# A change to a kernel

A Trainium2 kernel in raw Bass. Each change is traced through the code before it is run; then its result is given, and at the end why.

## The inputs

From the reference program:

~~~python
kernel_name = 'mk_adaln_d2_jaxref_r4_1f09a2'
~~~

The reference program's inputs, by name, type and shape:

~~~text
L0_attn_x: float32 [8, 512, 256]
L0_attn_W_ret: float32 [256, 256]
L0_attn_b_ret: float32 [256]
L0_attn_ln1_scale: float32 [256]
L0_attn_ln1_bias: float32 [256]
L0_attn_W1: float32 [256, 1024]
L0_attn_b1: float32 [1024]
L0_attn_W2: float32 [1024, 256]
L0_attn_b2: float32 [256]
L0_attn_ln2_scale: float32 [256]
L0_attn_ln2_bias: float32 [256]
L0_ffn_gate_w: float32 [256, 8]
L0_ffn_w1: float32 [8, 256, 128]
L0_ffn_b1: float32 [8, 128]
L0_ffn_w2: float32 [8, 128, 256]
L0_ffn_b2: float32 [8, 256]
L0_c: float32 [8, 256]
L0_wmod: float32 [256, 1536]
L1_attn_q_w: float32 [256, 256]
L1_attn_q_b: float32 [256]
L1_attn_k_w: float32 [256, 256]
L1_attn_k_b: float32 [256]
L1_attn_v_w: float32 [256, 256]
L1_attn_v_b: float32 [256]
L1_attn_o_w: float32 [256, 256]
L1_attn_o_b: float32 [256]
L1_attn_qn_scale: float32 [256]
L1_attn_kn_scale: float32 [256]
L1_ffn_sg_w: float32 [512, 256]
L1_ffn_su_w: float32 [512, 256]
L1_ffn_sd_w: float32 [256, 512]
L1_ffn_router_w: float32 [8, 256]
L1_ffn_routing_bias: float32 [8]
L1_ffn_wg: float32 [8, 512, 256]
L1_ffn_wu: float32 [8, 512, 256]
L1_ffn_wd: float32 [8, 256, 512]
L1_c: float32 [8, 256]
L1_wmod: float32 [256, 1536]
~~~

## The kernel

This version passes the check below. Parts that the changes do not touch are left out, as marked.

~~~python
from contextlib import ExitStack
import concourse.bass as bass
from concourse import mybir
F32 = mybir.dt.float32
F32R = mybir.dt.float32r
BF16 = mybir.dt.bfloat16
F16 = mybir.dt.float16
ALU = mybir.AluOpType
ACT = mybir.ActivationFunctionType
AX = mybir.AxisListType.X
P = 128
B, S, D = 8, 512, 256
NT = S // P
KC = D // P
F0 = 1024
MC = F0 // P
E = 8
F1 = 512
IC = F1 // P
H, HD = 16, 16
SA, CA, SB, CB = range(4)
MOD_CHUNK = (0, 1, 3, 4)
GA, GB = 2, 5
LN_EPS, RMS_EPS, SUM_EPS = 1e-5, 1e-8, 1e-8
SIG_SCALE = 2.0 ** 14
HEAD, REST = 0, 1
# ... lines 27 to 30 left out
        last = pe.matmul(out, left(i), right(j), start=n == 0, stop=n == len(steps) - 1)
    return last
class Core:
    def __init__(self, nc, ctx):
        self.nc, self.ctx, self.part_sems = nc, ctx, None
        self.x = self.sb("x", [P, B, NT, D])
# ... lines 37 to 43 stand in the diff
        self.neg_half = self.sb("neg_half", [P, B * NT])
        self.gates_dram = nc.dram_tensor("gates", [2, 2, B, D], F32, kind="Internal").ap()
        self.x_first, self.x_rest = self.sem("x_first"), self.sem("x_rest")
        self.constants = self.sem("constants")
        self.start = self.sem("start")
        self.passed = self.sem("passed")
    def sb(self, name, shape, dt=F32, ctx=None):
        return (ctx or self.ctx).enter_context(self.nc.sbuf_tensor(name, shape, dt))
    def sem(self, name):
        sem = self.nc.alloc_semaphore(name)
        if self.part_sems is not None:
            self.part_sems.append(sem)
        return sem
    def begin_part(self):
        self.part_sems = []
    def end_part(self):
        self.nc.clear_and_free_semaphores(self.part_sems)
        self.nc.all_engine_barrier()
# ... lines 62 to 68 stand in the diff
        silu_c = c.sb("silu_c", [P, 2, KC, B], ctx=ctx)
# ... lines 70 to 82 left out
        rows_done, rows_stored = c.sem("rows_done"), c.sem("rows_stored")
        heads_split, rests_split, ones_set = c.sem("heads_split"), c.sem("rests_split"), c.sem("ones_set")
        weights = ((raw_ret, w_ret), (raw_in, w_in), (raw_out, w_out))
        with nc.Block() as block:
            @block.sync
            def _(sp):
                sp.dma_start(cT[:], a["cT"]).then_inc(cond_loaded, 16)
                for l in range(2):
                    sp.dma_start(wmod[:, l], a[f"L{l}_wmod"].rearrange("(k p) n -> p k n", p=P)).then_inc(wmod_loaded, 16)
                x_in = a["L0_attn_x"].rearrange("b (t p) d -> p b t d", p=P)
                sp.dma_start(c.x[:, 0], x_in[:, 0]).then_inc(c.x_first, 16)
# ... lines 94 to 99 stand in the diff
                sp.dma_start(c.gates_dram.rearrange("l k b d -> b l k d"), gate_rows[:]).then_inc(rows_stored, 16)
                sp.wait_ge(rows_stored, 16)
                sp.dma_start(c.gate[:], c.gates_dram[0, 0].unsqueeze(0).broadcast_to([P, B, D])).then_inc(c.constants, 16)
            @block.gpsimd
            def _(pool):
                pool.memset(c.neg_half[:], -0.5).then_inc(c.start, 1)
                pool.memset(ones[:], 1.0).then_inc(ones_set, 1)
                pool.wait_ge(ones_set, 1)
                pool.affine_select(out=c.ident[:], in_=ones[:], compare_op=ALU.is_equal, fill=0.0, base=0,
                                   pattern=[[-1, P]], channel_multiplier=1).then_inc(ones_set, 1)
            @block.scalar
            def _(act):
                act.wait_ge(cond_loaded, 16)
                nc.scalar.activation(silu_c[:], cT[:], ACT.Silu).then_inc(silu_done, 1)
                for n, (raw, split) in enumerate(weights):
                    act.wait_ge(raw_loaded[n], 16)
                    nc.scalar.activation(split[:, HEAD], raw[:], ACT.Copy).then_inc(heads_split, 1)
            @block.tensor
            def _(pe):
                pe.wait_ge(silu_done, 1)
                pe.wait_ge(wmod_loaded, 32)
                for l in range(2):
                    for kind, chunk in enumerate(MOD_CHUNK):
                        for m in range(KC):
                            at = (kind * KC + m) * B
                            col = chunk * D + m * P
                            for k in range(KC):
                                last = nc.tensor.matmul(mod_ps[:, l, at:at + B], wmod[:, l, k, col:col + P],
                                                        silu_c[:, l, k, :], start=k == 0, stop=k == KC - 1)
                    last.then_inc(mod_done, 1)
                    for n, chunk in enumerate((GA, GB)):
                        for k in range(KC):
                            last = nc.tensor.matmul(gate_ps[0:B, l, n * D:(n + 1) * D], silu_c[:, l, k, :],
                                                    wmod[:, l, k, chunk * D:(chunk + 1) * D],
                                                    start=k == 0, stop=k == KC - 1)
# ... lines 135 to 140 stand in the diff
                rows = gate_rows[:].rearrange("b l k d -> b (l k d)")
                nc.vector.tensor_scalar(sign, g, 0.0, 2.0, ALU.is_ge, ALU.mult).then_inc(sign_done, 1)
                dve.wait_ge(sign_done, 1)
                nc.vector.tensor_scalar(sign, sign, -1.0, None, ALU.add).then_inc(sign_done, 1)
                dve.wait_ge(sign_done, 2)
                nc.vector.tensor_tensor(rows, g, sign, ALU.mult).then_inc(size_done, 1)
                dve.wait_ge(size_done, 1)
                nc.vector.scalar_tensor_tensor(out=rows, in0=rows, scalar=0.25, in1=sign, op0=ALU.max,
                                               op1=ALU.mult).then_inc(rows_done, 1)
                dve.wait_ge(mod_done, 2)
                for l in range(2):
                    m = mod_ps[:, l, 0:4 * KC * B].rearrange("p (i k b) -> p i k b", i=4, k=KC)
# ... lines 153 to 162 stand in the diff
        self.stats = c.sb(name + "_stats", [P, NT, 6], ctx=ctx)
        self.moments = c.sb(name + "_moments", [P, NT, 2], ctx=ctx)
        self.eps = eps
        self.shifted = c.sb(name + "_shifted", [P, NT], ctx=ctx)
        self.inv_std = c.sb(name + "_inv_std", [P, NT], ctx=ctx)
        self.stats_done, self.moments_done = c.sem(name + "_stats_done"), c.sem(name + "_moments_done")
        self.shifted_done, self.inv_done = c.sem(name + "_shifted_done"), c.sem(name + "_inv_done")
# ... lines 170 to 179 left out
    def invert(self, pool, b):
        pool.wait_ge(self.moments_done, b + 1)
        self.nc.gpsimd.tensor_tensor(self.shifted[:], self.moments[:, :, 1], self.eps, ALU.add).then_inc(
            self.shifted_done, 1)
        pool.wait_ge(self.shifted_done, b + 1)
        self.nc.gpsimd.tensor_tensor(self.inv_std[:], self.shifted[:], self.c.neg_half[:, 0:NT], ALU.pow).then_inc(
            self.inv_done, 1)
# ... lines 187 to 192 left out
def transposes(pe, c, to, tiles):
    for k in range(KC):
        for t in range(NT):
            last = pe.transpose(to[:, k, t * P:(t + 1) * P], tiles[:, t, k * P:(k + 1) * P], c.ident[:])
# ... lines 197 to 210 stand in the diff
        norm_x, norm_1 = Norm(c, ctx, "norm_x", eps[:]), Norm(c, ctx, "norm_1", eps[:])
        norm_2, norm_next = Norm(c, ctx, "norm_2", eps[:]), Norm(c, ctx, "norm_next", eps[:])
        xn, xn_next = sb("xn", [P, NT, D]), sb("xn_next", [P, NT, D])
        h, h_next = sb("h", [P, KC, S]), sb("h_next", [P, KC, S])
# ... lines 215 to 217 left out
        g = sb("g", [P, G_BUFS, S])
        hidden = sb("hidden", [P, 2, MC, S], F32R)
        gate_scale, gate_bias, y_scaled = sb("gate_scale", [P, D]), sb("gate_bias", [P, D]), sb("y_scaled", [P, NT, D])
        tp_ps = c.psum("tp_ps", 2, ctx)
# ... lines 222 to 228 stand in the diff
        h1_done, h1_split, in_done, g_done = c.sem("h1_done"), c.sem("h1_split"), c.sem("in_done"), c.sem("g_done")
        hidden_split, out_done = c.sem("hidden_split"), c.sem("out_done")
        gate_rows_done, x_biased, scaled_done, x_done = (c.sem("gate_rows_done"), c.sem("x_biased"),
                                                         c.sem("scaled_done"), c.sem("x_done"))
# ... lines 233 to 251 stand in the diff
                pool.memset(half[:], 0.5)
                pool.memset(ident_wide[:].bitcast(F32), 0.0)
                pool.memset(ones[:].bitcast(F32), 1.0)
                pool.memset(b_out_row[:].bitcast(F32), 0.0).then_inc(tables_set, 1)
                pool.wait_ge(tables_set, 1)
                for k in range(KC):
                    last = nc.gpsimd.tensor_copy(ident_wide[:, k, k * P:(k + 1) * P], c.ident[:])
                last.then_inc(tables_set, 1)
                pool.wait_ge(tables_loaded, N_TABLES)
                def keep_hT(b):
                    pool.wait_ge(c.start, 1)
                    pool.wait_ge(next_h_done, b + 1)
                    nc.gpsimd.tensor_copy(c.hT[:, :, b, :], h_next[:]).then_inc(hT_kept, 1)
                def rest_h0(b):
                    pool.wait_ge(h0_done, b + 1)
                    nc.gpsimd.tensor_tensor(h0_parts[:, REST], h[:], h0_parts[:, HEAD].bitcast(F32),
                                            ALU.subtract).then_inc(h0_split, 1)
# ... lines 269 to 302 left out
            def _(pe):
# ... lines 304 to 459 left out
            def _(dve):
# ... lines 461 to 571 left out
                update_x(B - 1)
# ... lines 573 to 609 stand in the diff
            if lo < hi:
                nc.vector.tensor_tensor(better[:, :, lo:hi, f], value[:, :, f:f + 1].broadcast_to([P, B * NT, hi - lo]),
                                        value[:, :, lo:hi], op)
    dve.drain()
    nc.vector.tensor_reduce(count, better[:, :, :, :], AX, ALU.add)
    dve.drain()
    nc.vector.tensor_scalar(coef, count, 2.0, None, ALU.is_lt)
    dve.drain()
    nc.vector.tensor_tensor(chosen, coef, value, ALU.mult)
# ... lines 619 to 625 stand in the diff
        peak, total, inv_total = (c.sb("gate_" + n, [P, N], ctx=ctx) for n in ("peak", "total", "inv_total"))
        shifted, power, gates, count, chosen = (c.sb("gate_" + n, [P, N, E], ctx=ctx)
# ... lines 628 to 647 stand in the diff
                dve.wait_ge(power_done, 1)
                nc.vector.tensor_reduce(total[:], power[:], AX, ALU.add)
                dve.drain()
                nc.vector.reciprocal(inv_total[:], total[:])
# ... lines 652 to 660 stand in the diff
            return c.sb("e0_" + name, shape, dt, ctx)
        b_up, b_down, ones, eps = sb("b_up", [P, E]), sb("b_down", [E, D]), sb("ones", [P, 1]), sb("eps", [P, NT])
        norm = Norm(c, ctx, "e0_norm", eps[:])
        h_parts, coef = sb("h_parts", [P, 2, KC, S], F32R), sb("coef", [P, NT, E])
        coefT, acc, y = sb("coefT", [E, S]), sb("acc", [P, NT, D]), sb("y", [P, NT, D])
        g, hidden = sb("g", [P, 2, S]), sb("hidden", [P, 2, 2, S], F32R)
        xn, squares = sb("xn", [P, NT, D]), sb("squares", [P, KC, S])
        tp_ps = c.psum("e0_tp_ps", 2, ctx)
# ... lines 669 to 681 stand in the diff
            def _(pool):
                def take_coef(b):
                    if not (isinstance(b, int) and b == 0):
# ... lines 685 to 698 stand in the diff
                    if e == 0:
                        pe.wait_ge(h_split, b + 1)
                    if e >= 2 or not (isinstance(b, int) and b == 0):
                        pe.wait_ge(g_done, E * b + e - 1)
# ... lines 703 to 705 left out
                def down(b, e):
                    pe.wait_ge(hidden_split, E * b + e + 1)
# ... lines 708 to 762 left out
            def _(act):
# ... lines 764 to 786 left out
                def modulate(b, k):
                    act.wait_ge(c.start, 1)
                    act.wait_ge(xT_done, b + 1)
                    shift, scale = c.mod[:, 1, SA, k, bass.ds(b, 1)], c.mod[:, 1, CA, k, bass.ds(b, 1)]
# ... lines 791 to 814 left out
            def _(dve):
# ... lines 816 to 839 left out
                def update_x(b):
                    dve.wait_ge(c.start, 1)
                    dve.wait_ge(y_done, b + 1)
                    nc.vector.tensor_tensor(c.x[:, b], c.x[:, b], y[:], ALU.add).then_inc(x_done, 1)
                def moments(b):
                    dve.wait_ge(c.start, 1)
                    dve.wait_ge(x_done, b + 1)
                    norm.gather(lambda t: c.x[:, b, t, :])
                    norm.aggregate(dve, b)
                def normalise(b):
                    norm.apply(dve, b, xn, lambda t: c.x[:, b, t, :], xn_done)
# ... lines 851 to 857 stand in the diff
                    for e in range(E):
# ... lines 859 to 866 left out
                dve.wait_ge(c.constants, 32)
# ... lines 868 to 876 left out
def attention_part(c, a, w_qk, w_v, w_o):
# ... lines 878 to 880 left out
    with ExitStack() as ctx:
        def sb(name, shape, dt=F32):
# ... lines 883 to 891 stand in the diff
        qkT = sb("qkT", [P, 2, PAIRS, S], F32R)
# ... lines 893 to 901 left out
        o_parts = sb("o_parts", [P, 2, KC, S], F32R)
        rows, gate_bias = sb("rows", [P, NT, D]), sb("gate_bias", [P, D])
# ... lines 904 to 915 stand in the diff
        N_TABLES = 16 * 6
# ... lines 917 to 920 left out
        with nc.Block() as block:
            @block.sync
            def _(sp):
                for name, to, n in (("qk_bias", qk_bias, 2 * D), ("L1_attn_v_b", v_bias, D), ("L1_attn_o_b", o_bias, D)):
                    sp.dma_start(to[:], a[name].unsqueeze(0).broadcast_to([P, n])).then_inc(tables_loaded, 16)
                sp.dma_start(cos[:], a["cos"]).then_inc(tables_loaded, 16)
                sp.dma_start(sin[:], a["sin"]).then_inc(tables_loaded, 16)
                sp.dma_start(router_w[:], a["router_w"].rearrange("(k p) e -> p k e", p=P)).then_inc(tables_loaded, 16)
                sp.dma_start(c.gate[:], c.gates_dram[1, 0].unsqueeze(0).broadcast_to([P, B, D])).then_inc(c.constants, 16)
            @block.gpsimd
            def _(pool):
# ... lines 932 to 970 left out
                def iteration(b, after):
# ... lines 972 to 984 left out
                    norm.invert(pool, b)
                    if after is not None:
# ... lines 987 to 995 stand in the diff
                for t in range(NT):
# ... lines 997 to 1005 left out
            def _(pe):
# ... lines 1007 to 1130 left out
            def _(act):
# ... lines 1132 to 1166 left out
                def modulate(b):
                    act.wait_ge(c.start, 1)
                    act.wait_ge(xT_done, b + 1)
                    for k in range(KC):
                        last = nc.scalar.activation(h[:, k, :], o_ps[:, k, :], ACT.Identity,
                                                    bias=c.mod[:, 1, SB, k, bass.ds(b, 1)],
                                                    scale=c.mod[:, 1, CB, k, bass.ds(b, 1)])
# ... lines 1174 to 1199 left out
            def _(dve):
                def rest_of_h(b):
                    dve.wait_ge(head_done, b + 1)
                    nc.vector.tensor_tensor(h_parts[:, REST], c.hT[:, :, b, :], h_parts[:, HEAD].bitcast(F32),
                                            ALU.subtract).then_inc(h_split, 1)
                def rotate(b, t):
                    dve.wait_ge(c.start, 1)
# ... lines 1207 to 1213 stand in the diff
                    to = turned[:, buf, :].rearrange("p (h d two) -> p h d two", two=2, d=HD // 2)
# ... lines 1215 to 1230 left out
                def rests(b, t):
                    dve.wait_ge(qk_head_done, NT * b + t + 1)
                    src = rotated[:, t % 2, :].rearrange("p (i h d) -> p i h d", i=2, d=HD)
                    to, of = by_head(t).bitcast(F32R), by_head(t)
# ... lines 1235 to 1245 left out
                def sum_parts(b, pair):
# ... lines 1247 to 1256 left out
                    to = rows[:, :, 2 * pair * HD:(2 * pair + 2) * HD].rearrange("p t (n d) -> p n t d", n=2)
# ... lines 1258 to 1300 left out
                def iteration(b, after):
# ... lines 1302 to 1328 left out
                    normalise(b)
# ... lines 1330 to 1338 stand in the diff
                keep_values(0, 0)
# ... lines 1340 to 1343 left out
                    rests(0, t)
# ... lines 1345 to 1380 stand in the diff
    CHUNK = (2 * KC * F1 + IC * D) // B
    with ExitStack() as ctx:
        def sb(name, shape, dt=F32):
# ... lines 1384 to 1390 stand in the diff
        down_ps = c.psum("e1_down_ps", NT, ctx)
        (raw_loaded, w_head_done, w_split, h_head_done, h_split, gate_done, up_done, silu_done, gu_done, hidden_head_done,
         hidden_split, down_done, acc_done, y_done, x_done, stored) = (
# ... lines 1394 to 1399 stand in the diff
            at = (2 * k + which) * F1 + i * P
            return weights(buf, part)[:, at:at + P]
        def down_rows(buf, part, i):
            at = 2 * KC * F1 + i * D
            return weights(buf, part)[:, at:at + D]
# ... lines 1405 to 1411 stand in the diff
                view = out.rearrange("b (t p) d -> b p t d", p=P)
                with sp.Fori(0, B) as b:
# ... lines 1414 to 1419 stand in the diff
                    pe.wait_ge(w_split, chunks)
                    pe.wait_ge(h_split, n + 1)
# ... lines 1422 to 1428 left out
                    pe.wait_ge(acc_done, n + 1)
# ... lines 1430 to 1444 left out
            def _(act):
# ... lines 1446 to 1449 left out
                def step(n, b, buf, after, more_weights):
                    def silu_of(i):
                        act.wait_ge(gate_done, IC * n + i + 1)
                        nc.scalar.activation(silu[:, i % 2, :], gate_ps[:, i % 2, :], ACT.Silu).then_inc(silu_done, 1)
                    silu_of(0)
                    act.wait_ge(acc_done, n + 1)
                    for i in range(IC):
# ... lines 1457 to 1459 left out
                        nc.scalar.activation(hidden[:, HEAD, i, :], gu[:, i % 2, :], ACT.Copy).then_inc(hidden_head_done, 1)
                    if after is not None:
                        act.wait_ge(up_done, IC * (n + 1))
# ... lines 1463 to 1468 stand in the diff
                head_of_h(0)
                with act.Fori(0, E // 2) as q:
# ... lines 1471 to 1479 left out
            def _(dve):
# ... lines 1481 to 1488 left out
                def step(n, b, buf, after, more_weights):
# ... lines 1490 to 1509 left out
                    dve.wait_ge(down_done, n + 1)
# ... lines 1511 to 1514 left out
                    last.then_inc(acc_done, 1)
                def finish(b):
                    dve.wait_ge(acc_done, b + E * B + 2)
                    nc.vector.tensor_tensor(acc[:, b], acc[:, b], c.gate[:, b, :].unsqueeze(1).broadcast_to([P, NT, D]),
# ... lines 1519 to 1529 stand in the diff
                dve.wait_ge(c.constants, 64)
                with dve.Fori(0, E // 2) as q:
# ... lines 1532 to 1540 left out
def program(nc, a, out):
    with ExitStack() as ctx:
        c = Core(nc, ctx)
        with ExitStack() as weights:
# ... lines 1545 to 1572 stand in the diff
    return np.ascontiguousarray(v.reshape(-1, P).T)
def layout(i):
    import numpy as np
    o = {"cT": np.ascontiguousarray(np.stack([i[f"L{l}_c"].T.reshape(KC, P, B).transpose(1, 0, 2) for l in range(2)], 1))}
    for name, of in (("b_ret", "L0_attn_b_ret"), ("ln1_scale", "L0_attn_ln1_scale"), ("ln1_bias", "L0_attn_ln1_bias"),
                     ("b_in", "L0_attn_b1"), ("e0_b_up", "L0_ffn_b1"), ("qn_scale", "L1_attn_qn_scale"),
                     ("kn_scale", "L1_attn_kn_scale")):
# ... lines 1580 to 1584 left out
    for name, of in (("wqT", "L1_attn_q_w"), ("wkT", "L1_attn_k_w"), ("wvT", "L1_attn_v_w"), ("woT", "L1_attn_o_w"),
                     ("router_w", "L1_ffn_router_w")):
# ... lines 1587 to 1589 left out
    experts = []
    for gate, up, down in [tuple(i["L1_ffn_" + n] for n in ("sg_w", "su_w", "sd_w"))] + [
            tuple(i["L1_ffn_" + n][e] for n in ("wg", "wu", "wd")) for e in range(E)]:
# ... lines 1593 to 1615 left out
~~~

## The check

Each version is built for the chip and then run in the instruction-level simulator with its race detector on. The run must end, and the outputs must be finite and agree with the reference within bounds. A version can fail by a data race, a semaphore race, a deadlock, NaN or inf, wrong values, a read of memory that it has not written, or a refusal by the build. The simulator fills memory that was never written with NaN and refuses most reads of bytes that still belong to an earlier tile.

## Change 1, to the kernel above

~~~diff
--- before.py
+++ after.py
@@ -37,7 +37,8 @@
         self.hT = self.sb("hT", [P, KC, B, S])
         self.logits = self.sb("logits", [P, B, NT, E])
         self.coef = self.sb("coef", [P, B, NT, E])
-        self.square_sum = self.sb("square_sum", [P, B, NT])
+        self.mean_square = self.sb("mean_square", [P, B, NT])
+        self.inv_rms = self.sb("inv_rms", [P, B, NT])
         self.mod = self.sb("mod", [P, 2, 4, KC, B])
         self.gate = self.sb("gate", [P, B, D])
         self.ident = self.sb("ident", [P, P])
@@ -62,7 +63,7 @@
         self.part_sems = None
     def psum(self, name, n, ctx):
         return ctx.enter_context(self.nc.psum_tensor(name, [P, n, 512], F32))
-def modulation_and_weights(c, a, w_ret, w_in, w_out):
+def modulation_and_weights(c, a, tables, w_ret, w_in, w_out):
     nc = c.nc
     with ExitStack() as ctx:
         cT = c.sb("cT", [P, 2, KC, B], ctx=ctx)
@@ -94,6 +95,7 @@
                 sp.dma_start(raw_ret[:], a["L0_attn_W_ret"].rearrange("(k p) n -> p k n", p=P)).then_inc(raw_loaded[0], 16)
                 sp.dma_start(raw_in[:], a["L0_attn_W1"].rearrange("(k p) n -> p k n", p=P)).then_inc(raw_loaded[1], 16)
                 sp.dma_start(raw_out[:], a["L0_attn_W2"].rearrange("(k p) n -> p k n", p=P)).then_inc(raw_loaded[2], 16)
+                tables.load(sp, a)
                 for b in range(1, B):
                     sp.dma_start(c.x[:, b], x_in[:, b]).then_inc(c.x_rest, 16)
                 sp.wait_ge(rows_done, 1)
@@ -135,6 +137,10 @@
                     last.then_inc(gates_done, 1)
             @block.vector
             def _(dve):
+                for n, (raw, split) in enumerate(weights):
+                    dve.wait_ge(heads_split, n + 1)
+                    nc.vector.tensor_tensor(split[:, REST], raw[:], split[:, HEAD].bitcast(F32),
+                                            ALU.subtract).then_inc(rests_split, 1)
                 dve.wait_ge(gates_done, 2)
                 g = gate_ps[0:B, :, :].rearrange("b l n -> b (l n)")
                 sign = gate_sign[:].rearrange("b l k d -> b (l k d)")
@@ -153,10 +159,21 @@
                     for i in range(4):
                         nc.vector.tensor_scalar(c.mod[:, l, i], m[:, i], 1.0 if i in (CA, CB) else 0.0, None,
                                                 ALU.add).then_inc(mod_scales, 1)
-                for n, (raw, split) in enumerate(weights):
-                    dve.wait_ge(heads_split, n + 1)
-                    nc.vector.tensor_tensor(split[:, REST], raw[:], split[:, HEAD].bitcast(F32),
-                                            ALU.subtract).then_inc(rests_split, 1)
+class RetentionTables:
+    def __init__(self, c, ctx):
+        self.b_ret, self.ln1_scale, self.ln1_bias = (c.sb(n, [P, KC], ctx=ctx) for n in ("b_ret", "ln1_scale", "ln1_bias"))
+        self.b_in, self.gate_w = c.sb("b_in", [P, MC], ctx=ctx), c.sb("gate_w", [P, KC, E], ctx=ctx)
+        self.ln2_scale, self.ln2_bias = c.sb("ln2_scale", [P, D], ctx=ctx), c.sb("ln2_bias", [P, D], ctx=ctx)
+        self.b_out = c.sb("b_out", [1, D], ctx=ctx)
+        self.loaded = c.sem("tables_loaded")
+        self.LOADS = 8
+    def load(self, sp, a):
+        for name in ("b_ret", "ln1_scale", "ln1_bias", "b_in"):
+            sp.dma_start(vars(self)[name][:], a[name]).then_inc(self.loaded, 16)
+        for name in ("ln2_scale", "ln2_bias"):
+            sp.dma_start(vars(self)[name][:], a["L0_attn_" + name].unsqueeze(0).broadcast_to([P, D])).then_inc(self.loaded, 16)
+        sp.dma_start(self.b_out[:], a["L0_attn_b2"].unsqueeze(0)).then_inc(self.loaded, 16)
+        sp.dma_start(self.gate_w[:], a["L0_ffn_gate_w"].rearrange("(k p) e -> p k e", p=P)).then_inc(self.loaded, 16)
 class Norm:
     def __init__(self, c, ctx, name, eps):
         self.c, self.nc = c, c.nc
@@ -197,14 +214,14 @@
     return last
 def rows_of(ps, t):
     return ps[:, t // 2, (t % 2) * D:(t % 2 + 1) * D]
-def retention_part(c, a, w_ret, w_in, w_out):
+def retention_part(c, tables, w_ret, w_in, w_out):
     nc = c.nc
     with ExitStack() as ctx:
         def sb(name, shape, dt=F32):
             return c.sb(name, shape, dt, ctx)
-        b_ret, ln1_scale, ln1_bias = sb("b_ret", [P, KC]), sb("ln1_scale", [P, KC]), sb("ln1_bias", [P, KC])
-        b_in, gate_w = sb("b_in", [P, MC]), sb("gate_w", [P, KC, E])
-        ln2_scale, ln2_bias, b_out = sb("ln2_scale", [P, D]), sb("ln2_bias", [P, D]), sb("b_out", [1, D])
+        b_ret, ln1_scale, ln1_bias, b_in, gate_w = (tables.b_ret, tables.ln1_scale, tables.ln1_bias, tables.b_in,
+                                                    tables.gate_w)
+        ln2_scale, ln2_bias, b_out = tables.ln2_scale, tables.ln2_bias, tables.b_out
         half, eps = sb("half", [P, S]), sb("ln_eps", [P, NT])
         ident_wide = sb("ident_wide", [P, KC, D], F32R)
         ones, b_out_row = sb("ones", [P, P], F32R), sb("b_out_row", [P, D], F32R)
@@ -222,7 +239,7 @@
         ret_ps = c.psum("ret_ps", 2, ctx)
         in_ps = c.psum("in_ps", 2, ctx)
         out_ps = c.psum("out_ps", 2, ctx)
-        tables_loaded, tables_set, b_out_head = c.sem("tables_loaded"), c.sem("tables_set"), c.sem("b_out_head")
+        tables_loaded, tables_set, b_out_head = tables.loaded, c.sem("tables_set"), c.sem("b_out_head")
         xn_done, xT_done, h0_done, h0_split = c.sem("xn_done"), c.sem("xT_done"), c.sem("h0_done"), c.sem("h0_split")
         ret_done, sig_done, average_done = c.sem("ret_done"), c.sem("sig_done"), c.sem("average_done")
         sum_done, sumT_done, n1_done, n1T_done = c.sem("sum_done"), c.sem("sumT_done"), c.sem("n1_done"), c.sem("n1T_done")
@@ -233,19 +250,9 @@
         next_done, nextT_done = c.sem("next_done"), c.sem("nextT_done")
         next_h_done, hT_kept = c.sem("next_h_done"), c.sem("hT_kept")
         logits_done, logits_kept, sums_read = c.sem("logits_done"), c.sem("logits_kept"), c.sem("sums_read")
-        COLUMNS = (("b_ret", b_ret), ("ln1_scale", ln1_scale), ("ln1_bias", ln1_bias), ("b_in", b_in))
-        ROWS = (("L0_attn_ln2_scale", ln2_scale), ("L0_attn_ln2_bias", ln2_bias))
-        N_TABLES = 16 * (len(COLUMNS) + len(ROWS) + 2)
+        N_TABLES = 16 * tables.LOADS
         SET_BY_POOL = 2
         with nc.Block() as block:
-            @block.sync
-            def _(sp):
-                for name, to in COLUMNS:
-                    sp.dma_start(to[:], a[name]).then_inc(tables_loaded, 16)
-                for name, to in ROWS:
-                    sp.dma_start(to[:], a[name].unsqueeze(0).broadcast_to([P, D])).then_inc(tables_loaded, 16)
-                sp.dma_start(b_out[:], a["L0_attn_b2"].unsqueeze(0)).then_inc(tables_loaded, 16)
-                sp.dma_start(gate_w[:], a["L0_ffn_gate_w"].rearrange("(k p) e -> p k e", p=P)).then_inc(tables_loaded, 16)
             @block.gpsimd
             def _(pool):
                 pool.memset(eps[:], LN_EPS)
@@ -573,37 +580,31 @@
                 moments_next(B - 1)
                 normalise_next(B - 1)
                 keep_logits(B - 1)
-def split_weights(c, name, weights):
+def weight_splitter(c, ctx, name, weights):
     nc = c.nc
-    with ExitStack() as ctx:
-        raw = [c.sb(f"{name}_raw_{n}", [P, split.shape[2], split.shape[3]], ctx=ctx) for n, (_, split, _) in enumerate(weights)]
-        scales = [c.sb(f"{name}_scale_{n}", [P, split.shape[2]], ctx=ctx) for n, (_, split, _) in enumerate(weights)]
-        loaded = [c.sem(f"{name}_loaded_{n}") for n in range(len(weights))]
-        scaled, heads_done, rests_done = c.sem(name + "_scaled"), c.sem(name + "_heads"), c.sem(name + "_rests")
-        with nc.Block() as block:
-            @block.sync
-            def _(sp):
-                for n, (view, split, scale) in enumerate(weights):
-                    if scale is not None:
-                        sp.dma_start(scales[n][:], scale).then_inc(loaded[n], 16)
-                    sp.dma_start(raw[n][:], view).then_inc(loaded[n], 16)
-            @block.vector
-            def _(dve):
-                for n, (view, split, scale) in enumerate(weights):
-                    dve.wait_ge(loaded[n], 16 if scale is None else 32)
-                    for k in range(split.shape[2]):
-                        last = nc.vector.tensor_scalar(raw[n][:, k, :], raw[n][:, k, :],
-                                                       1.0 if scale is None else scales[n][:, k:k + 1], None, ALU.mult)
-                    last.then_inc(scaled, 1)
-                for n, (view, split, scale) in enumerate(weights):
-                    dve.wait_ge(heads_done, n + 1)
-                    nc.vector.tensor_tensor(split[:, REST], raw[n][:], split[:, HEAD].bitcast(F32),
-                                            ALU.subtract).then_inc(rests_done, 1)
-            @block.scalar
-            def _(act):
-                for n, (view, split, scale) in enumerate(weights):
-                    act.wait_ge(scaled, n + 1)
-                    nc.scalar.activation(split[:, HEAD], raw[n][:], ACT.Copy).then_inc(heads_done, 1)
+    raw = [c.sb(f"{name}_raw_{n}", [P, split.shape[2], split.shape[3]], ctx=ctx) for n, (_, split, _) in enumerate(weights)]
+    scales = [c.sb(f"{name}_scale_{n}", [P, split.shape[2]], ctx=ctx) for n, (_, split, _) in enumerate(weights)]
+    loaded = [c.sem(f"{name}_loaded_{n}") for n in range(len(weights))]
+    scaled, head_done, rest_done = c.sem(name + "_scaled"), c.sem(name + "_head_done"), c.sem(name + "_rest_done")
+    def load(sp):
+        for n, (view, split, scale) in enumerate(weights):
+            if scale is not None:
+                sp.dma_start(scales[n][:], scale).then_inc(loaded[n], 16)
+            sp.dma_start(raw[n][:], view).then_inc(loaded[n], 16)
+    def split(pool):
+        n_scaled = 0
+        for n, (view, to, scale) in enumerate(weights):
+            pool.wait_ge(loaded[n], 16 if scale is None else 32)
+            if scale is not None:
+                for k in range(to.shape[2]):
+                    nc.gpsimd.tensor_scalar(raw[n][:, k, :], raw[n][:, k, :], scales[n][:, k:k + 1], 1.0, ALU.mult,
+                                            ALU.mult).then_inc(scaled, 1)
+                    n_scaled += 1
+                pool.wait_ge(scaled, n_scaled)
+            nc.gpsimd.tensor_copy(to[:, HEAD], raw[n][:]).then_inc(head_done, 1)
+            pool.wait_ge(head_done, n + 1)
+            nc.gpsimd.tensor_tensor(to[:, REST], raw[n][:], to[:, HEAD].bitcast(F32), ALU.subtract).then_inc(rest_done, 1)
+    return load, split
 def choose(nc, dve, value, better, count, chosen, weight_sum, coef):
     for f in range(E):
         for lo, hi, op in ((0, f, ALU.is_gt), (f + 1, E, ALU.is_ge)):
@@ -619,7 +620,7 @@
     dve.drain()
     nc.vector.tensor_reduce(weight_sum, chosen, AX, ALU.add)
     dve.drain()
-def softmax_router(c):
+def softmax_router(c, a, w_up, w_down):
     nc = c.nc
     N = B * NT
     with ExitStack() as ctx:
@@ -628,20 +629,36 @@
                                                 for n in ("shifted", "power", "values", "count", "chosen"))
         weight_sum, better = c.sb("gate_weight_sum", [P, N], ctx=ctx), c.sb("gate_better", [P, N, E, E], ctx=ctx)
         shifted_done, power_done = c.sem("gate_shifted_done"), c.sem("gate_power_done")
+        better_zeroed = c.sem("gate_better_zeroed")
+        raw_up, raw_down = c.sb("raw_up", [P, E * KC, P], ctx=ctx), c.sb("raw_down", [P, E, D], ctx=ctx)
+        up_loaded, down_loaded = c.sem("raw_up_loaded"), c.sem("raw_down_loaded")
+        heads_done, rests_done = c.sem("e0_w_heads"), c.sem("e0_w_rests")
         logits, coef = c.logits[:].rearrange("p b t e -> p (b t) e"), c.coef[:].rearrange("p b t e -> p (b t) e")
         def spread(v):
             return v[:].unsqueeze(2).broadcast_to([P, N, E])
         with nc.Block() as block:
             @block.sync
             def _(sp):
+                sp.dma_start(raw_up[:], a["L0_ffn_w1"].rearrange("e (k p) n -> p (e k) n", p=P)).then_inc(up_loaded, 16)
+                sp.dma_start(raw_down[:], a["L0_ffn_w2"].rearrange("e p n -> p e n")).then_inc(down_loaded, 16)
                 sp.dma_start(c.gate[:], c.gates_dram[0, 1].unsqueeze(0).broadcast_to([P, B, D])).then_inc(c.constants, 16)
             @block.scalar
             def _(act):
                 act.wait_ge(shifted_done, 1)
                 nc.scalar.activation(power[:], shifted[:], ACT.Exp).then_inc(power_done, 1)
+                act.wait_ge(up_loaded, 16)
+                nc.scalar.activation(w_up[:, HEAD], raw_up[:], ACT.Identity).then_inc(heads_done, 1)
+                act.wait_ge(down_loaded, 16)
+                nc.scalar.activation(w_down[:, HEAD], raw_down[:], ACT.Identity).then_inc(heads_done, 1)
+            @block.gpsimd
+            def _(pool):
+                pool.memset(better[:], 0.0).then_inc(better_zeroed, 1)
+                for n, (raw, split) in enumerate(((raw_up, w_up), (raw_down, w_down))):
+                    pool.wait_ge(heads_done, n + 1)
+                    nc.gpsimd.tensor_tensor(split[:, REST], raw[:], split[:, HEAD].bitcast(F32),
+                                            ALU.subtract).then_inc(rests_done, 1)
             @block.vector
             def _(dve):
-                nc.vector.memset(better[:], 0.0)
                 nc.vector.tensor_reduce(peak[:], logits, AX, ALU.max)
                 dve.drain()
                 nc.vector.tensor_tensor(shifted[:], logits, spread(peak), ALU.subtract).then_inc(shifted_done, 1)
@@ -652,9 +669,10 @@
                 dve.drain()
                 nc.vector.tensor_tensor(gates[:], power[:], spread(inv_total), ALU.mult)
                 dve.drain()
+                dve.wait_ge(better_zeroed, 1)
                 choose(nc, dve, gates[:], better, count[:], chosen[:], weight_sum[:], coef)
                 nc.vector.tensor_tensor(coef, coef, spread(weight_sum), ALU.mult)
-def gelu_experts_part(c, a, w_up, w_down):
+def gelu_experts_part(c, a, w_up, w_down, load_next_weights, next_weights):
     nc = c.nc
     with ExitStack() as ctx:
         def sb(name, shape, dt=F32):
@@ -669,13 +687,14 @@
         up_ps = c.psum("e0_up_ps", 2, ctx)
         down_ps = [c.psum(f"e0_down_ps_{n}", 2, ctx) for n in range(2)]
         (tables_loaded, tables_set, head_done, h_split, coef_done, coefT_done, coefT_kept, bias_done, acc_set, up_done,
-         g_done, hidden_split, down_done, acc_done, y_done, x_done, xn_done, xT_done, next_done, squares_done, kept) = (
+         g_done, hidden_split, down_done, acc_done, y_done, x_done, xn_done, xT_done, next_done, squares_done, kept, rms_done) = (
             c.sem("e0_" + n) for n in
             ("tables_loaded tables_set head_done h_split coef_done coefT_done coefT_kept bias_done acc_set up_done "
-             "g_done hidden_split down_done acc_done y_done x_done xn_done xT_done next_done squares_done kept").split())
+             "g_done hidden_split down_done acc_done y_done x_done xn_done xT_done next_done squares_done kept rms_done").split())
         with nc.Block() as block:
             @block.sync
             def _(sp):
+                load_next_weights(sp)
                 sp.dma_start(b_up[:], a["e0_b_up"]).then_inc(tables_loaded, 16)
                 sp.dma_start(b_down[:], a["L0_ffn_b2"]).then_inc(tables_loaded, 16)
             @block.gpsimd
@@ -685,14 +704,25 @@
                         pool.wait_ge(c.start, 1)
                         pool.wait_ge(coefT_done, b)
                     nc.gpsimd.tensor_copy(coef[:], c.coef[:, b]).then_inc(coef_done, 1)
+                def invert_rms(b):
+                    pool.wait_ge(c.start, 1)
+                    pool.wait_ge(kept, b + 1)
+                    nc.gpsimd.tensor_tensor(c.inv_rms[:, b], c.mean_square[:, b], c.neg_half[:, 0:NT], ALU.pow
+                                            ).then_inc(rms_done, 1)
                 pool.memset(ones[:], 1.0)
                 pool.memset(eps[:], LN_EPS).then_inc(tables_set, 1)
                 pool.wait_ge(tables_set, 1)
                 take_coef(0)
-                with pool.Fori(0, B - 1) as b:
+                next_weights(pool)
+                take_coef(1)
+                norm.invert(pool, 0)
+                with pool.Fori(1, B - 1) as b:
                     take_coef(b + 1)
+                    invert_rms(b - 1)
                     norm.invert(pool, b)
+                invert_rms(B - 2)
                 norm.invert(pool, B - 1)
+                invert_rms(B - 1)
             @block.tensor
             def _(pe):
                 def up(b, e):
@@ -851,7 +881,8 @@
                 def keep_sums(b):
                     dve.wait_ge(c.start, 1)
                     dve.wait_ge(squares_done, b + 1)
-                    nc.vector.tensor_copy(c.square_sum[:, b], tp_ps[:, 0, 0:NT]).then_inc(kept, 1)
+                    nc.vector.tensor_scalar(c.mean_square[:, b], tp_ps[:, 0, 0:NT], 1.0 / D, RMS_EPS, ALU.mult,
+                                            ALU.add).then_inc(kept, 1)
                 TAIL = {0: update_x, 1: moments, 2: normalise, 6: keep_sums}
                 def iteration(b, first=False, final=False):
                     rest_hidden(b, 0)
@@ -883,9 +914,8 @@
             return c.sb("at_" + name, shape, dt, ctx)
         qk_bias, v_bias, o_bias = sb("qk_bias", [P, 2 * D]), sb("v_bias", [P, D]), sb("o_bias", [P, D])
         cos, sin, router_w = sb("cos", [P, NT, HD]), sb("sin", [P, NT, HD]), sb("router_w", [P, KC, E])
-        eps, rms_eps = sb("eps", [P, NT]), sb("rms_eps", [P, B * NT])
+        eps = sb("eps", [P, NT])
         norm = Norm(c, ctx, "at_norm", eps[:])
-        mean_square, inv_rms = sb("mean_square", [P, B * NT]), sb("inv_rms", [P, B, NT])
         h_parts = sb("h_parts", [P, 2, KC, S], F32R)
         qk, turned, rotated = sb("qk", [P, 2, 2 * D]), sb("turned", [P, 2, 2 * D]), sb("rotated", [P, 2, 2 * D])
         wide = sb("wide", [P, 2, 4 * S])
@@ -904,12 +934,12 @@
         a_ps = c.psum("at_a_ps", 2, ctx)
         sc_ps = c.psum("at_sc_ps", 4, ctx)
         o_ps = c.psum("at_o_ps", 2, ctx)
-        (tables_loaded, tables_set, ms_done, inv_rms_done, head_done, h_split, qk_done, v_done, qk_scaled, v_kept,
+        (tables_loaded, tables_set, head_done, h_split, qk_done, v_done, qk_scaled, v_kept,
          cos_done, rot_done, sin_done, qk_head_done, qk_split, qkT_done, qkT_kept, v1_done, v_split, score_done, sig_done, sig_head_done,
          sig_split, av_done, sum_done, inv_done, heads_done, oT_done, o_head_done, o_split, proj_done, gated,
          x_biased, x_done, xn_done, xT_done, next_done, hT_kept, logits_done, logits_kept, gb_done) = (
             c.sem("at_" + n) for n in
-            ("tables_loaded tables_set ms_done inv_rms_done head_done h_split qk_done v_done qk_scaled v_kept "
+            ("tables_loaded tables_set head_done h_split qk_done v_done qk_scaled v_kept "
              "cos_done rot_done sin_done qk_head_done qk_split qkT_done qkT_kept v1_done v_split score_done sig_done sig_head_done "
              "sig_split av_done sum_done inv_done heads_done oT_done o_head_done o_split proj_done gated "
              "x_biased x_done xn_done xT_done next_done hT_kept logits_done logits_kept gb_done").split())
@@ -987,9 +1017,6 @@
                         keep_v_part(after, 2)
                 pool.memset(eps[:], LN_EPS)
                 pool.memset(v_parts[:, :, :, VW - 1], 1.0).then_inc(tables_set, 1)
-                pool.wait_ge(ms_done, 1)
-                nc.gpsimd.tensor_tensor(inv_rms[:].rearrange("p b t -> p (b t)"), mean_square[:], c.neg_half[:],
-                                        ALU.pow).then_inc(inv_rms_done, 1)
                 pool.wait_ge(tables_loaded, N_TABLES)
                 pool.wait_ge(c.constants, 48)
                 pool.wait_ge(tables_set, 1)
@@ -1207,7 +1234,7 @@
                     dve.wait_ge(qk_done, NT * b + t + 1)
                     buf = t % 2
                     nc.vector.scalar_tensor_tensor(out=qk[:, buf, :], in0=a_ps[:, buf, :],
-                                                   scalar=inv_rms[:, b, t:t + 1], in1=qk_bias[:], op0=ALU.mult,
+                                                   scalar=c.inv_rms[:, b, t:t + 1], in1=qk_bias[:], op0=ALU.mult,
                                                    op1=ALU.add).then_inc(qk_scaled, 1)
                     dve.wait_ge(qk_scaled, NT * b + t + 1)
                     src = qk[:, buf, :].rearrange("p (h d two) -> p h d two", two=2, d=HD // 2)
@@ -1330,9 +1357,6 @@
                     keep_hT(b)
                     keep_logits(b)
                     dve.wait_ge(hT_kept, b + 1)
-                nc.vector.tensor_scalar(mean_square[:], c.square_sum[:].rearrange("p b t -> p (b t)"), 1.0 / D, RMS_EPS,
-                                        ALU.mult, ALU.add).then_inc(ms_done, 1)
-                dve.wait_ge(inv_rms_done, 1)
                 dve.wait_ge(tables_loaded, N_TABLES)
                 dve.wait_ge(c.constants, 48)
                 rest_of_h(0)
@@ -1345,36 +1369,6 @@
                 with dve.Fori(0, B - 1) as b:
                     iteration(b, b + 1)
                 iteration(B - 1, None)
-def sigmoid_router(c, a):
-    nc = c.nc
-    N = B * NT
-    with ExitStack() as ctx:
-        weight_sum, inv_sum = c.sb("route_weight_sum", [P, N], ctx=ctx), c.sb("route_inv_sum", [P, N], ctx=ctx)
-        biased, probs, count, chosen = (c.sb("route_" + n, [P, N, E], ctx=ctx)
-                                        for n in ("biased", "probs", "count", "chosen"))
-        bias, better = c.sb("route_bias", [P, E], ctx=ctx), c.sb("route_better", [P, N, E, E], ctx=ctx)
-        bias_loaded, biased_done, probs_done = c.sem("route_bias_loaded"), c.sem("route_biased_done"), c.sem("route_probs_done")
-        logits, coef = c.logits[:].rearrange("p b t e -> p (b t) e"), c.coef[:].rearrange("p b t e -> p (b t) e")
-        with nc.Block() as block:
-            @block.sync
-            def _(sp):
-                sp.dma_start(bias[:], a["L1_ffn_routing_bias"].unsqueeze(0).broadcast_to([P, E])).then_inc(bias_loaded, 16)
-                sp.dma_start(c.gate[:], c.gates_dram[1, 1].unsqueeze(0).broadcast_to([P, B, D])).then_inc(c.constants, 16)
-            @block.scalar
-            def _(act):
-                act.wait_ge(biased_done, 1)
-                nc.scalar.activation(probs[:], biased[:], ACT.Sigmoid).then_inc(probs_done, 1)
-            @block.vector
-            def _(dve):
-                nc.vector.memset(better[:], 0.0)
-                dve.wait_ge(bias_loaded, 16)
-                nc.vector.tensor_tensor(biased[:], logits, bias[:].unsqueeze(1).broadcast_to([P, N, E]),
-                                        ALU.add).then_inc(biased_done, 1)
-                dve.wait_ge(probs_done, 1)
-                choose(nc, dve, probs[:], better, count[:], chosen[:], weight_sum[:], coef)
-                nc.vector.reciprocal(inv_sum[:], weight_sum[:])
-                dve.drain()
-                nc.vector.tensor_tensor(coef, chosen[:], inv_sum[:].unsqueeze(2).broadcast_to([P, N, E]), ALU.mult)
 def silu_experts_part(c, a, out):
     nc = c.nc
     NX = E + 1
@@ -1384,7 +1378,9 @@
             return c.sb("e1_" + name, shape, dt, ctx)
         raw, w = sb("raw", [P, B, CHUNK]), sb("w", [P, 2, 2, B, CHUNK], F32R)
         h_parts, hidden = sb("h_parts", [P, 2, KC, S], F32R), sb("hidden", [P, 2, IC, S], F32R)
-        silu, gu = sb("silu", [P, 2, S]), sb("gu", [P, 2, S])
+        gu_silu = sb("gu_silu", [P, 4 * S])
+        silu = gu_silu[:, 0:2 * S].rearrange("p (u s) -> p u s", u=2)
+        gu = gu_silu[:, 2 * S:].rearrange("p (u s) -> p u s", u=2)
         acc, coef = sb("acc", [P, B, NT, D]), sb("coef", [P, NX * B, NT])
         gate_ps = c.psum("e1_gate_ps", 2, ctx)
         up_ps = c.psum("e1_up_ps", 2, ctx)
@@ -1394,6 +1390,13 @@
             c.sem("e1_" + n) for n in
             ("raw_loaded w_head_done w_split h_head_done h_split gate_done up_done silu_done gu_done hidden_head_done "
              "hidden_split down_done acc_done y_done x_done stored").split())
+        N = B * NT
+        weight_sum, inv_sum = sb("weight_sum", [P, N]), sb("inv_sum", [P, N])
+        probs, count, chosen = (sb(n, [P, N, E]) for n in ("probs", "count", "chosen"))
+        bias = sb("bias", [P, E])
+        better = gu_silu[:].rearrange("p (n e f) -> p n e f", e=E, f=E)
+        bias_loaded, zeroed, biased_done, probs_done = (c.sem("e1_" + n) for n in
+                                                        ("bias_loaded", "zeroed", "biased_done", "probs_done"))
         def weights(buf, part):
             return w[:, buf, part].rearrange("p b c -> p (b c)")
         def gate_up(buf, part, k, which, i):
@@ -1405,7 +1408,9 @@
         with nc.Block() as block:
             @block.sync
             def _(sp):
+                sp.dma_start(bias[:], a["L1_ffn_routing_bias"].unsqueeze(0).broadcast_to([P, E])).then_inc(bias_loaded, 16)
                 sp.dma_start(raw[:], a["experts"][0]).then_inc(raw_loaded, 16)
+                sp.dma_start(c.gate[:], c.gates_dram[1, 1].unsqueeze(0).broadcast_to([P, B, D])).then_inc(c.constants, 16)
                 with sp.Fori(1, NX) as x:
                     sp.wait_ge(w_split, B * x)
                     sp.dma_start(raw[:], a["experts"][x]).then_inc(raw_loaded, 16)
@@ -1414,6 +1419,10 @@
                     sp.wait_ge(x_done, b + 1)
                     sp.dma_start(view[b], c.x[:, b]).then_inc(stored, 16)
                 sp.wait_ge(stored, 16 * B)
+            @block.gpsimd
+            def _(pool):
+                pool.memset(gu_silu[:], 0.0).then_inc(zeroed, 1)
+                pool.memset(acc[:], 0.0).then_inc(zeroed, 1)
             @block.tensor
             def _(pe):
                 def step(n, buf, chunks):
@@ -1463,6 +1472,9 @@
                         head_of_h(after)
                     if more_weights:
                         split_weight_heads(b, 1 - buf)
+                act.wait_ge(biased_done, 1)
+                nc.scalar.activation(probs[:], c.logits[:].rearrange("p b t e -> p (b t) e"), ACT.Sigmoid
+                                     ).then_inc(probs_done, 1)
                 act.wait_ge(raw_loaded, 16)
                 for b in range(B):
                     split_weight_heads(b, 0)
@@ -1519,11 +1531,22 @@
                                             ALU.mult).then_inc(y_done, 1)
                     dve.wait_ge(y_done, b + 1)
                     nc.vector.tensor_tensor(c.x[:, b], c.x[:, b], acc[:, b], ALU.add).then_inc(x_done, 1)
-                nc.vector.memset(acc[:], 0.0).then_inc(acc_done, 1)
+                logits = c.logits[:].rearrange("p b t e -> p (b t) e")
+                chosen_coef = c.coef[:].rearrange("p b t e -> p (b t) e")
+                dve.wait_ge(bias_loaded, 16)
+                nc.vector.tensor_tensor(logits, logits, bias[:].unsqueeze(1).broadcast_to([P, N, E]),
+                                        ALU.add).then_inc(biased_done, 1)
+                dve.wait_ge(zeroed, 1)
+                dve.wait_ge(probs_done, 1)
+                choose(nc, dve, probs[:], better, count[:], chosen[:], weight_sum[:], chosen_coef)
+                nc.vector.reciprocal(inv_sum[:], weight_sum[:])
+                dve.drain()
                 nc.vector.memset(coef[:, 0:B, :], 1.0)
-                nc.vector.tensor_copy(coef[:, B:, :].rearrange("p (e b) t -> p (b t) e", e=E),
-                                      c.coef[:].rearrange("p b t e -> p (b t) e"))
+                nc.vector.tensor_tensor(coef[:, B:, :].rearrange("p (e b) t -> p (b t) e", e=E), chosen[:],
+                                        inv_sum[:].unsqueeze(2).broadcast_to([P, N, E]), ALU.mult)
                 dve.drain()
+                dve.wait_ge(zeroed, 2)
+                dve.sem_inc(acc_done, 1)
                 for b in range(B):
                     split_weight_rests(b, b, 0)
                 rest_of_h(0, 0)
@@ -1545,28 +1568,27 @@
             w_ret = c.sb("w_ret", [P, 2, KC, D], F32R, weights)
             w_in = c.sb("w_in", [P, 2, KC, F0], F32R, weights)
             w_out = c.sb("w_out", [P, 2, MC, D], F32R, weights)
-            modulation_and_weights(c, a, w_ret, w_in, w_out)
+            tables = RetentionTables(c, weights)
+            modulation_and_weights(c, a, tables, w_ret, w_in, w_out)
             c.begin_part()
-            retention_part(c, a, w_ret, w_in, w_out)
+            retention_part(c, tables, w_ret, w_in, w_out)
             c.end_part()
-        with ExitStack() as weights:
-            w_up = c.sb("e0_w_up", [P, 2, E * KC, P], F32R, weights)
-            w_down = c.sb("e0_w_down", [P, 2, E, D], F32R, weights)
-            split_weights(c, "e0_w", ((a["L0_ffn_w1"].rearrange("e (k p) n -> p (e k) n", p=P), w_up, None),
-                                      (a["L0_ffn_w2"].rearrange("e p n -> p e n"), w_down, None)))
-            softmax_router(c)
-            gelu_experts_part(c, a, w_up, w_down)
         with ExitStack() as weights:
             w_qk = c.sb("w_qk", [P, 2, KC, 2 * D], F32R, weights)
             w_v = c.sb("w_v", [P, 2, KC, D], F32R, weights)
             w_o = c.sb("w_o", [P, 2, KC, D], F32R, weights)
-            chunks = "(k p) n -> p k n"
-            split_weights(c, "at_w", ((a["wqT"].rearrange(chunks, p=P), w_qk[:, :, :, 0:D], a["qn_scale"]),
-                                      (a["wkT"].rearrange(chunks, p=P), w_qk[:, :, :, D:2 * D], a["kn_scale"]),
-                                      (a["wvT"].rearrange(chunks, p=P), w_v, None),
-                                      (a["woT"].rearrange(chunks, p=P), w_o, None)))
+            with ExitStack() as experts:
+                w_up = c.sb("e0_w_up", [P, 2, E * KC, P], F32R, experts)
+                w_down = c.sb("e0_w_down", [P, 2, E, D], F32R, experts)
+                softmax_router(c, a, w_up, w_down)
+                chunks = "(k p) n -> p k n"
+                load_weights, split_weights = weight_splitter(
+                    c, experts, "at_w", ((a["wqT"].rearrange(chunks, p=P), w_qk[:, :, :, 0:D], a["qn_scale"]),
+                                         (a["wkT"].rearrange(chunks, p=P), w_qk[:, :, :, D:2 * D], a["kn_scale"]),
+                                         (a["wvT"].rearrange(chunks, p=P), w_v, None),
+                                         (a["woT"].rearrange(chunks, p=P), w_o, None)))
+                gelu_experts_part(c, a, w_up, w_down, load_weights, split_weights)
             attention_part(c, a, w_qk, w_v, w_o)
-        sigmoid_router(c, a)
         silu_experts_part(c, a, out)
 def _columns(v):
     import numpy as np
~~~

### Trace

1. The hunks, in the diff's order.
- Core: `square_sum` becomes `mean_square` and `inv_rms`, each [P, 8, 4].
- Modulation: takes `tables` and issues `tables.load(sp, a)`. The DVE rest-splits move to the front of its stream.
- `RetentionTables`: eight tables, held by the `weights` stack, and `tables_loaded`. `retention_part` loses its sync body.
- `split_weights` becomes `weight_splitter`, run by SP and Pool inside the GELU part.
- `softmax_router`: loads and splits `w_up`, `w_down`; Pool zeroes `better`.
- GELU part: Pool order changes, `invert_rms` is added, and `keep_sums` now scales.
- Attention: `ms_done`, `inv_rms_done` and their work go; `c.inv_rms` is read.
- `sigmoid_router` is folded into the SiLU part; `better`, `silu` and `gu` share `gu_silu`; Pool zeroes `acc`.
- `program`: attention weights now live during the GELU part.

2. Modulation. Can DVE block at the front? It waits `heads_split` 1, 2, 3. ACT raises these after `silu_done` and `raw_loaded[n]`, and SP issues all three raw loads before `sp.wait_ge(rows_done, 1)`. PE does not depend on the splits. DVE then reaches `gates_done` 2 and later `rows_done`. No cycle.

3. Tables. `vars(self)[name]` finds `b_ret`, `ln1_scale`, `ln1_bias`, `b_in`. The DMAs number 4 + 2 + 1 + 1 = 8, so `N_TABLES = 16 * tables.LOADS` = 128, as before (4 + 2 + 2). Could `end_part` or reuse of space break them? The semaphore is allocated before `begin_part`, so it is outside `part_sems`. The buffers sit in `weights`, which outlives both parts, so loads still in flight at the end of modulation land in live memory. The printed Pool stream waits for 128. The Trainium skill says a DMA's data has landed only at its full increment; 128 is the full count of all eight.

4. Softmax router. SP loads `raw_up` and `raw_down` on separate semaphores; ACT waits 16 on each and writes HEAD; Pool waits `heads_done` 1 and 2 and writes REST. Shapes are [P, 16, 128] and [P, 8, 256], equal on both sides. ACT runs Exp first, needing only `shifted_done` from DVE. `better` is zeroed by Pool and `dve.wait_ge(better_zeroed, 1)` precedes `choose`, which never writes the diagonal. Covered. Pool touches SBUF only.

5. Splitter. For n = 0, `loaded[0]` reaches 32 from scale plus raw, and 32 is the total. Two `tensor_scalar` calls raise `scaled` to 2 and the wait is for 2; n = 1 waits for 4; n = 2, 3 wait 16 and skip scaling. `tensor_copy` raises `head_done`, the wait is n + 1, then REST is computed. Each same-engine read has its wait. `to` for wq is `w_qk[:, :, :, 0:D]`, so `to.shape[2]` = 2 and raw is [P, 2, 256]. Does the copy fill an F32R head properly? The kernel already writes F32R `ident_wide` with a Pool `tensor_copy`; the Trainium skill does not say how Pool rounds F32R. REST is computed from whatever HEAD holds, so if the copy rounds HEAD to F32R, head plus rest still represents the value to within the second rounding.

6. GELU Pool order. `take_coef(0)`, the splits, `take_coef(1)` waiting `coefT_done` 1, then `norm.invert(0)`. First trip b = 1: `take_coef(2)` waits 2, `invert_rms(0)` waits `kept` 1, `norm.invert(1)`. Middle b = 4: `take_coef(5)`, `invert_rms(3)` on `kept` 4, `norm.invert(4)`. Last b = 6: `take_coef(7)`, `invert_rms(5)`, `norm.invert(6)`; after it `invert_rms(6)`, `norm.invert(7)`, `invert_rms(7)`. All eight rows are inverted.

7. Does the new `kept` wait form a cycle? `TAIL` places update 0, moments 1, normalise 2, keep_sums 6, so sums for b − 1 follow only `norm.invert(b − 1)`, done in the previous trip, and the coefficients for b and b + 1 are already ahead in Pool's stream. `moments(b)` comes a DVE iteration later, after `keep_sums(b − 1)`. Thus `invert_rms(b − 1)` before `norm.invert(b)` matches DVE order. The body of `iteration` is left out, but the `TAIL` line fixes this order. No cycle.

8. `keep_sums` reads PSUM on DVE and writes fp32 SBUF with (sum × 1/256 + 1e-8), the formula removed from attention. Pool reads `mean_square` only after `kept` and applies pow −0.5 with `neg_half[:, 0:4]`, shape [P, 4]. Attention reads `c.inv_rms[:, b, t:t + 1]` in the following Block, after the Block that wrote it. No printed attention line still waits on `ms_done` or `inv_rms_done`.

9. SiLU part, space in bytes per partition. Core: 32768 + 32768 + 1024 + 1024 + 128 + 128 + 512 + 8192 + 512 + 128 = 77184. The part: raw 12288, w 49152, h_parts 8192, hidden 16384, gu_silu 8192, acc 32768, coef 1152, sums 256, three score buffers 3072, bias 32 = 131488. The total is 208672 against about 212,800 (the skill's SBUF page gives about 208 KiB usable). It fits with about 4,100 to spare. The GELU part holds 75 + 16 + 32 + 8 KiB-scale buffers plus about 40 KiB, well below.

10. SiLU routing. DVE waits `bias_loaded` 16, adds in place into `c.logits`, raises `biased_done`; ACT makes `probs`; DVE waits `probs_done`. ACT's wait stands before its weight heads, and nothing in DVE's routing needs those heads. No deadlock.

11. The alias. `better` is 32·8·8 = 2048 floats and `gu_silu` is 4·512 = 2048, so it covers all of `silu` and `gu`. `silu_of(0)` writes before `act.wait_ge(acc_done, n + 1)`; can it hit `better` while `choose` uses it? It waits `gate_done`, whose matmuls follow `pe.wait_ge(w_split, chunks)` and `pe.wait_ge(h_split, n + 1)`. DVE raises both only after routing and its drains. The last reader of `better` is the count reduction, followed by `dve.drain()`. The early ACT write is ordered.

12. `zeroed`: Pool clears `gu_silu`, then `acc`. Could the second clear satisfy the wait for 1? Each Q7 core works in order and an instruction completes only when all eight cores have finished, so the `acc` clear cannot complete before the other. DVE waits 1 before `choose` and 2 before `dve.sem_inc(acc_done, 1)`. That is a sequencer increment, which the PSUM page warns is no completion signal for earlier engine work; here the data it announces is Pool's `acc`, held by the wait for 2, while DVE's own `coef` is drained first. `acc_done` starts at 1 as before, so `b + E * B + 2` still fits.

13. `coef[:, B:, :]` gets `chosen` × `inv_sum` through the view formerly used for the copy; `inv_sum` is drained. The gate DMA follows the end of attention; increments give 16, 32, 48, 64 and `dve.wait_ge(c.constants, 64)` remains.

14. No fault emerged. The riskiest new access is the ACT write to `silu` over `better`, closed by `pe.wait_ge(w_split, chunks)` behind DVE's routing; next come the tight SiLU space and the unseen rounding of Pool's F32R copy. The forecast is a pass.

Verdict before the run: it passes the check (chance of passing: 82 in 100).

### Result

The version failed with a data race.

~~~text
RaceCondition: Single-core race (core 0)
READ(gate) without proper synchronization with prior op WRITE(gate) that updates constants to 16, but this READ only waited on constants >= 0. The prior op is SDMA packets on HWDGE queue of SP (qSPDynamicHW) engines 0,1,2,3,4,5,6,7,8,9,10,11,12,13,14,15 (#23 on engine 0).
Prior Instruction I-77 :  SP DMACopy wait:S[rows_stored]>=16 out=[dt.float32@gate_set:[[2048, 128], [1, 2048]]] in=[dt.float32@gates_set:[[0, 128], [1, 2048]]] queue=qSPDynamicHW mode=Copy oob_is_err=True cce_op=AluOpType.bypass single_packet=False ant_dge_precooked=True  update:S[constants]+=16
Current Instruction I-208 :  PL TensorTensor wait:S[start]>=1 out=[dt.float32@gate_scale_set:[[256, 128], [1, 256]]] in=[dt.float32@gate_set:[[2048, 128], [1, 256]], dt.float32@ln2_scale_set:[[256, 128], [1, 256]]] op=AluOpType.mult 
~~~

## Trying a fix

The message sets `gate_scale`'s Pool multiply, I-208, which waited only on `start`, against I-77, the SP DMA that fills `c.gate` and raises `constants` to 16. Before the change SP issued that DMA in modulation and all eight table loads after it, in the next Block. Their strongly ordered increments came behind the gate data, so Pool's wait for `tables_loaded` 128 also covered `gate`. Now `tables.load(sp, a)` stands before `sp.wait_ge(rows_done, 1)` and the gate DMA, and 128 says nothing of it. Step 3 counted the tables alone. The repair must order Pool's reads after `constants` 16. A wait beside Pool's table wait does so and keeps the early loads. The later gate users already have printed waits for 32, 48 and 64.

~~~diff
--- before.py
+++ after.py
@@ -266,4 +266,5 @@
                 last.then_inc(tables_set, 1)
                 pool.wait_ge(tables_loaded, N_TABLES)
+                pool.wait_ge(c.constants, 16)
                 def keep_hT(b):
                     pool.wait_ge(c.start, 1)
~~~

Only one DMA has raised `constants` by then, so 16 is its full count, and its issue depends on nothing in the retention part: no deadlock. The next increment comes from a later Block, behind this wait. No space is added. The main risk is a left-out reader, perhaps of `c.x` behind `x_rest` or of `gate` on DVE, that leaned on the old order too; after that, a fault in the later parts that this one hid. Chance of passing: 80 in 100.

The patched version passed the check.

The run confirms that the added wait ends the reported race and that the check finds no other fault behind it; the patched version was not run on a chip. The patch cures the fault: Pool's read now stands behind the full count of the gate load. It gives up no part of the change, and the table loads stay in modulation. The forecast's worry about left-out readers was a guess, and the run bore none of it out.

## Why change 1 failed

The deciding rule comes from the message and the Trainium skill's DMA page: a reader of the data of a DMA that SP issues, like the gate load here, needs a wait that implies its full completion. Such a wait rests, directly or through another engine's signal, on the DMA's own full increment or, on the same queue, on later increments from all of the same engines, since each lands after every earlier write of its engine. Before the change the 128-partition table loads, on the same 16 engines as the gate load, gave the second kind.

On a chip the read is unordered too and could see unfinished `gate` bytes. Whether timing hides it is not run.

The trace in hindsight. Step 3 went wrong. It asked whether the buffers and the semaphore survive, but never what else the wait on 128 had been ordering when the loads stood behind the gate load on SP.

The printed code gave the clue: Pool in `attention_part` waits `pool.wait_ge(c.constants, 48)` beside its table wait, and the printed retention Pool stream has no such wait for 16. The Pool read of `c.gate` itself is left out, but `gate_scale` is allocated there.

Step 13 counted 16, 32, 48, 64 and named only the wait for 64, without asking who waits for 16. Step 14 then found no fault and ranked the `silu` write over `better` as the riskiest access, leaving Pool's read of `gate` off its list. The space sum in step 9 recounts correctly to 208672, leaving about 4,100.

To carry over. When DMA loads move earlier on an issuing queue, list every other transfer that used to precede them there, and check that each reader of those transfers is still ordered after their full completion, by their own semaphore or by another wait that implies it. The moved loads' count no longer does.
